# A change to a kernel

A Trainium2 kernel in raw Bass. Each change is traced through the code before it is run; then its result is given, and at the end why.

## The inputs

From the reference program:

~~~python
kernel_name = 'mk_audio_tower_d1_tok_audfeat768_r4_ad7947'
~~~

The reference program's inputs, by name, type and shape:

~~~text
x: float32 [32, 375, 192]
L0_tok_gamma: float32 [192]
L0_tok_beta: float32 [192]
L0_tok_w: float32 [192]
L0_tok_b: float32 [1]
L0_attn_w_qkv: float32 [192, 576]
L0_attn_b_qkv: float32 [576]
L0_attn_w_l: float32 [12, 12]
L0_attn_b_l: float32 [12]
L0_attn_w_w: float32 [12, 12]
L0_attn_b_w: float32 [12]
L0_attn_w_proj: float32 [192, 192]
L0_attn_b_proj: float32 [192]
L0_ffn_router_w: float32 [8, 192]
L0_ffn_Wg: float32 [8, 768, 192]
L0_ffn_Wu: float32 [8, 768, 192]
L0_ffn_Wd: float32 [8, 192, 768]
~~~

## The kernel

This version passes the check below. Parts that the changes do not touch are left out, as marked.

~~~python
import concourse.bass as bass
from concourse import mybir
from contextlib import ExitStack
F32 = mybir.dt.float32
F32R = mybir.dt.float32r
U32 = mybir.dt.uint32
I32 = mybir.dt.int32
ALU = mybir.AluOpType
ACT = mybir.ActivationFunctionType
AX = mybir.AxisListType
B, N, C = 32, 375, 192
KEEP = int(N * 0.7)
# ... lines 13 to 21 left out
TILE = 88
# ... lines 23 to 58 left out
T = B * KEEP
# ... lines 60 to 62 left out
SLOTS = -(-(E * REGION + (TILES + 2) * 128) // 128 ** 2) * 128 ** 2
# ... lines 64 to 67 left out
def build(nc, x, tok, early_w, late_w, WgT, WuT, WdT, out, xs, who, n_rows):
    outer = ExitStack()
    with outer:
        outer.enter_context(nc.allow_non_contiguous_dma(reason="biases and slot numbers"))
        def sem(name):
            return outer.enter_context(nc.semaphore(name))
        def alloc(ctx, name, shape, dt=F32, side=None):
            return ctx.enter_context(nc.sbuf_tensor(name, shape, dt, side=side))
# ... lines 76 to 102 left out
        att = ExitStack()
# ... lines 104 to 116 left out
        x_in = alloc(att, "x_in", [TILE, 3, XW])
        qs = alloc(att, "qs", [128, 2, QP])
        nobody = alloc(att, "nobody", [128, 128, 2], U32)
        blank = alloc(att, "blank", [128, DUP])
        xr = alloc(att, "xr", [NP, X_RING, TPP, XW])
        tokp = alloc(att, "tokp", [NP, sum(TOK.values())])
        gw = alloc(att, "gw", [NP, C])
        c0 = alloc(att, "c0", [NP, 1])
        c1 = alloc(att, "c1", [NP, 1])
        stats = alloc(att, "stats", [NP, TPP, 6])
        junk = alloc(att, "junk", [NP, 2, N])
        parts = alloc(att, "parts", [NP, TPP, C])
        dots = alloc(att, "dots", [NP, X_RING, TPP])
        score = alloc(att, "score", [NP, X_RING, TPP])
        sve = alloc(att, "sve", [NP, TPP])
        sra = alloc(att, "sra", [NP, TPP])
        srb = alloc(att, "srb", [NP, TPP])
        earlier = alloc(att, "earlier", [NP, TPP, N])
        row0 = alloc(att, "row0", [NP, B])
        sc_wide = alloc(att, "sc_wide", [NP, TPP, NP])
        above = alloc(att, "above", [NP, TPP])
        equal = alloc(att, "equal", [NP, TPP])
        place = alloc(att, "place", [NP, X_RING, TPP], U32)
        late = alloc(att, "late", [128, sum(LATE.values())], side="right")
        bqk = late[:, columns(LATE, "bqk")]
        wl = late[:, columns(LATE, "wl")].rearrange("p (j h) -> p j h", j=2)
        blr = late[:, columns(LATE, "blr")]
        mix = late[:, columns(LATE, "mix")]
        wp = late[:, columns(LATE, "wp")].rearrange("p (k c) -> p k c", k=QUADS)
        bp = late[0:TILE, columns(LATE, "bp")]
        rw = late[0:CH, columns(LATE, "rw")].rearrange("p (j e) -> p j e", j=2)
        half = alloc(att, "half", [128, 3], side="right")
        idc = alloc(att, "idc", [TILE, 3], side="right")
        nmax = alloc(att, "nmax", [128, RT], side="right")
        zsum = alloc(att, "zsum", [128, RT], side="right")
        rz = alloc(att, "rz", [128, RT], side="right")
        oT = alloc(att, "oT", [128, QUADS, KEEP], side="right")
        x_res = alloc(att, "x_res", [TILE, 3, C], side="right")
        hres = alloc(att, "hres", [TILE, 3, C], side="right")
        n2 = alloc(att, "n2", [TILE, 3, C], side="right")
        n2T = alloc(att, "n2T", [CH, 2, KEEP], side="right")
        st2 = alloc(att, "st2", [TILE, 3, 6], side="right")
        mv2 = alloc(att, "mv2", [TILE, 3, 2], side="right")
        ve = alloc(att, "ve", [TILE, 3], side="right")
        ra = alloc(att, "ra", [TILE, 3], side="right")
        rb = alloc(att, "rb", [TILE, 3], side="right")
        lg = alloc(att, "lg", [TILE, 3, E], side="right")
        mx = alloc(att, "mx", [TILE, 3, 8], side="right")
        ix = alloc(att, "ix", [TILE, 3, 8], U32, side="right")
        ixf = alloc(att, "ixf", [TILE, 3, 2], side="right")
        oh = alloc(att, "oh", [TILE, 2, 3, E], side="right")
        ohs = alloc(att, "ohs", [TILE, 3, E], side="right")
        dl = alloc(att, "dl", [TILE, 3], side="right")
        ed = alloc(att, "ed", [TILE, 3], side="right")
        ed1 = alloc(att, "ed1", [TILE, 3], side="right")
# ... lines 172 to 179 stand in the diff
        wg, wu = wgu[:, 0, :], wgu[:, 1, :]
        wd = alloc(ffn, "wd", [128, E * (F // 128) * C])
        hh = alloc(ffn, "hh", [128, 2, F])
        who_all = alloc(ffn, "who_all", [128, TILES * 2], U32)
        from_row = alloc(ffn, "from_row", [128, 2], U32)
        to_row = alloc(ffn, "to_row", [128, 2], U32)
        xg = alloc(ffn, "xg", [128, 2, DUP])
        x_hi = alloc(ffn, "x_hi", [128, 2, 2, 128], F32R)
        x_lo = alloc(ffn, "x_lo", [128, 2, 2, 128], F32R)
        sg = alloc(ffn, "sg", [128, F])
        hT = alloc(ffn, "hT", [128, F // 128, 128])
        yo = alloc(ffn, "yo", [128, 2, C])
        w3 = [w.rearrange("p (j e f) -> p j e f", j=3, e=E) for w in (wg, wu)]
        raw3 = [w.bitcast(F32) for w in w3]
        ffn.close()
        dve_passed, pool_passed = sem("dve_passed"), sem("pool_passed")
        pool_c = sem("pool_c")
        consts_ready = sem("consts_ready")
        x_loaded = [sem(f"x_loaded{i}") for i in range(X_RING)]
        tok_loaded = sem("tok_loaded")
        dve_prep, dve_stat, dve_rank, pool_sel = sem("dve_prep"), sem("dve_stat"), sem("dve_rank"), sem("pool_sel")
        dots_ready, score_ready = sem("dots_ready"), sem("score_ready")
        wide_ready, rows_ready, place_ready = sem("wide_ready"), sem("rows_ready"), sem("place_ready")
        scattered = [sem(f"scattered{i}") for i in range(X_RING)]
        w_loaded = sem("w_loaded")
        prep_ready = sem("prep_ready")
        x_in_loaded = sem("x_in_loaded")
        x_res_loaded, x_res_ready = sem("x_res_loaded"), sem("x_res_ready")
        hn_ready, hnT_psum, hnT_ready = sem("hn_ready"), sem("hnT_psum"), sem("hnT_ready")
        q_psum, qs_ready, k_psum, kT_ready = sem("q_psum"), sem("qs_ready"), sem("k_psum"), sem("kT_ready")
        v_psum, v_ready = sem("v_psum"), sem("v_ready")
        qh_hi, qh_lo = sem("qh_hi"), sem("qh_lo")
        bq_ready, q_full_ready = sem("bq_ready"), sem("q_full_ready")
        bl_hi, bl_ready = sem("bl_hi"), sem("bl_ready")
        w_hi_ready, w_lo_ready, hnT_hi, kT_hi = sem("w_hi_ready"), sem("w_lo_ready"), sem("hnT_hi"), sem("kT_hi")
        kT_again = sem("kT_again")
        s_psum, max_done = sem("s_psum"), sem("max_done")
        exp_done, rz_ready, wz_ready = sem("exp_done"), sem("rz_ready"), sem("wz_ready")
        t_psum, p_ready = sem("t_psum"), sem("p_ready")
        u_psum, oT_ready = sem("u_psum"), sem("oT_ready")
        proj_psum, hres_ready, n2_ready = sem("proj_psum"), sem("hres_ready"), sem("n2_ready")
        ve_ready, pool_norm = sem("ve_ready"), sem("pool_norm")
        n2T_psum, n2T_ready, router_psum = sem("n2T_psum"), sem("n2T_ready"), sem("router_psum")
        oh_ready, pos_psum, pos_used = sem("oh_ready"), sem("pos_psum"), sem("pos_used")
        dl_ready, ed_ready = sem("dl_ready"), sem("ed_ready")
        slots_ready, ids_sent = sem("slots_ready"), sem("ids_sent")
        blank_ready = sem("blank_ready")
        ids_zeroed = sem("ids_zeroed")
        dve_post, dve_route, dve_slot = sem("dve_post"), sem("dve_route"), sem("dve_slot")
        h_stored, n_stored = sem("h_stored"), sem("n_stored")
        att_over = sem("att_over")
        wd_loaded = sem("wd_loaded")
        raw_loaded = [[sem(f"{name}_loaded{e}") for e in range(E)] for name in ("gate", "up")]
        first_hi, rest_hi = sem("first_hi"), sem("rest_hi")
        first_split, rest_split = sem("first_split"), sem("rest_split")
        tab_cols, tab_psum = sem("tab_cols"), sem("tab_psum")
        x_hi_ready = sem("x_hi_ready")
        tab_ready = sem("tab_ready")
        dve_tab = sem("dve_tab")
        who_loaded = [sem(f"who_loaded{i}") for i in range(2)]
        index_ready = sem("index_ready")
        added = sem("added")
        xg_loaded = [sem(f"xg_loaded{i}") for i in range(2)]
        xgT_psum, x_lo_ready = sem("xgT_psum"), sem("x_lo_ready")
        gu_psum, silu_done, hh_ready = sem("gu_psum"), sem("silu_done"), sem("hh_ready")
        hT_psum, hT_ready, y_psum, y_ready = sem("hT_psum"), sem("hT_ready"), sem("y_psum"), sem("y_ready")
        block = outer.enter_context(nc.Block())
        class Chain:
            def __init__(self, eng, signal, per):
                self.eng, self.sem, self.per, self.n, self.base = eng, signal, per, 0, 0
            def start(self, n):
                self.base, self.n = n * self.per, 0
            def mark(self, ins):
                self.n += 1
                ins.then_inc(self.sem, 1)
            def sync(self, apart=None):
                if apart is not None:
                    wait_apart(self.eng, self.sem, self.base + self.n, apart)
                else:
                    self.eng.wait_ge(self.sem, self.base + self.n)
            def link(self, ins):
                self.mark(ins)
                self.sync()
            def end(self):
                assert self.n == self.per, (self.n, self.per)
        def wait_apart(eng, signal, value, passed):
            eng.wait_ge(signal, value)
            eng.sem_inc(passed, 1)
        def wait(eng, signal, value):
            if not isinstance(value, int) or value > 0:
                eng.wait_ge(signal, value)
        def batches(eng, body, between={}):
            for b in range(B):
                body(b, b % 2, b > 0, True, b < B - 1)
            body(B, B % 2, True, False, False, between)
        def batches_ahead(eng, body, between=None):
            for b in range(B):
                body(b, b % 2, b > 0, True, b < B - 1, b < B - 2)
            if between is not None:
                between()
            body(B, B % 2, True, False, False, False)
        def w_blocks(j):
            pairs = []
            for i in range(2):
                pairs.append((lambda w, c=i * DUP: w[:, c:c + CA], w_raw[:, j, i * C:i * C + CA]))
                pairs.append((lambda w, c=i * DUP + CA: w[:, c:c + 2 * CB].rearrange("p (a q) -> p a q", a=2),
                              w_raw[:, j, i * C + CA:i * C + C].unsqueeze(1).to_broadcast([128, 2, CB])))
            pairs.append((lambda w: w[:, 2 * DUP:2 * DUP + C], w_raw[:, j, 2 * C:3 * C]))
            return pairs
        def tok_rows(b, t):
            return bass.ds(b * KEEP + TILE * t, SIZES[t])
# ... lines 291 to 318 left out
        def _(sp):
            sp.sem_inc(h_stored, 32)
            sp.sem_inc(n_stored, 64)
            xv = x.rearrange("b (p t) c -> p b t c", t=TPP)
            def load_rows(s):
                sp.dma_start(xr[:, s % X_RING, :, 0:C], xv[:, s]).then_inc(x_loaded[s % X_RING], 16)
            load_rows(0)
            sp.dma_start(tokp[:], tok).then_inc(tok_loaded, 16)
            sp.wait_ge(x_loaded[0], 16)
            load_rows(1)
            sp.dma_start(early[:], early_w).then_inc(w_loaded, 16)
            load_rows(2)
            sp.dma_start(late[:], late_w).then_inc(w_loaded, 16)
            def load_x(b):
                sp.dma_start(x_in[:, 0:2, :], xs[bass.ds(b * N, 2 * TILE), :].rearrange("(t p) w -> p t w", p=TILE)).then_inc(x_in_loaded, 16)
                sp.dma_start(x_in[0:SIZES[2], 2, :], xs[bass.ds(b * N + 2 * TILE, SIZES[2]), :]).then_inc(x_in_loaded, 16)
            def load_res(b):
                sp.dma_start(x_res[:, 0:2, :], xs[bass.ds(b * N, 2 * TILE), 0:C].rearrange("(t p) w -> p t w", p=TILE)).then_inc(x_res_loaded, 16)
                sp.dma_start(x_res[0:SIZES[2], 2, :], xs[bass.ds(b * N + 2 * TILE, SIZES[2]), 0:C]).then_inc(x_res_loaded, 16)
            def store(b):
                sp.wait_ge(hres_ready, b + 1)
                sp.dma_start(out[bass.ds(b * KEEP, 2 * TILE), :].rearrange("(t p) w -> p t w", p=TILE), hres[:, 0:2, :]).then_inc(h_stored, 16)
                sp.dma_start(out[tok_rows(b, 2), :], hres[0:SIZES[2], 2, :]).then_inc(h_stored, 16)
                sp.wait_ge(n2_ready, b + 1)
                for c, src in ((slice(0, C), slice(0, C)), (slice(C, DUP), slice(CA, C))):
                    sp.dma_start(n_rows[bass.ds(b * KEEP, 2 * TILE), c].rearrange("(t p) w -> p t w", p=TILE), n2[:, 0:2, src]).then_inc(n_stored, 16)
                    sp.dma_start(n_rows[tok_rows(b, 2), c], n2[0:SIZES[2], 2, src]).then_inc(n_stored, 16)
            def chosen(s):
                sp.wait_ge(scattered[s % X_RING], 16 * TPP * (s // X_RING + 1))
            chosen(0)
            load_x(0)
            load_rows(X_RING)
            chosen(1)
            sp.wait_ge(hn_ready, 1)
            load_x(1)
            load_rows(X_RING + 1)
            sp.wait_ge(blank_ready, 1)
            for k in range(BLANKS):
                sp.dma_start(who.rearrange("(k p n) o -> k p n o", p=128, n=128)[k], nobody[:]).then_inc(ids_zeroed, 16)
            sp.dma_start(n_rows[T:T + 128, :], blank[:]).then_inc(ids_zeroed, 16)
            sp.dma_start(out[T:T + 128, :], blank[:, 0:C]).then_inc(ids_zeroed, 16)
            def body(b, odd, prev, this, nxt, nxt2):
                if nxt2:
                    chosen(b + 2)
                    sp.wait_ge(hn_ready, b + 2)
                    load_x(b + 2)
                if b + 2 + X_RING < B:
                    load_rows(b + 2 + X_RING)
                if prev:
                    store(b - 1)
                if this:
                    load_res(b)
            def load_weights(experts):
                for e in experts:
                    for k in range(2):
                        src = (WgT, WuT)[k][:, e * 2 * F:(e + 1) * 2 * F].rearrange("p (j f) -> p j f", j=2)
                        sp.dma_start(raw3[k][:, 1:3, e, :], src).then_inc(raw_loaded[k][e], 16)
            def heads_over():
                sp.wait_ge(u_psum, 2 * QUADS * B)
                sp.wait_ge(ids_zeroed, 16 * (BLANKS + 2))
                load_weights(range(0, E // 2))
            batches_ahead(sp, body, heads_over)
            load_weights(range(E // 2, E))
            sp.dma_start(wd[:], WdT).then_inc(wd_loaded, 16)
            sp.wait_ge(att_over, 4)
            sp.wait_ge(n_stored, 64 * B + 64)
            sp.wait_ge(h_stored, 32 * B + 32)
            sp.wait_ge(tab_ready, 1)
            sp.wait_ge(ids_sent, 16 * 6 * B)
            def load_who(i, s, n):
                at = sp.value_load(tile_at[0:1, bass.ds(i, 1)], min_val=0, max_val=SLOTS - 128)
                if not isinstance(n, int):
                    sp.wait_ge(who_loaded[s], 16 * n)
                sp.dma_start(who_all[:, bass.ds(2 * i, 2)], who[bass.ds(at, 128), :]).then_inc(who_loaded[s], 16)
            for s in range(2):
                load_who(s, s, 0)
            with sp.Fori(1, TILES // 2) as n:
                for s in range(2):
                    load_who(2 * n + s, s, n)
            sp.wait_ge(added, 16 * TILES)
        @block.gpsimd
        def _(pool):
            ch = Chain(pool, pool_c, 0)
            ch.link(pool.memset(ident[:], 0.0))
            ch.link(pool.affine_select(out=ident[:], in_=ident[:], compare_op=ALU.not_equal, fill=1.0, base=0,
                                       pattern=[[-1, 128]], channel_multiplier=1))
            ch.link(pool.memset(half[:], -0.5))
            ch.link(pool.memset(earlier[:], 1.0))
            for t in range(TPP):
                ch.link(pool.affine_select(out=earlier[:, t, :].rearrange("p (a q) -> p a q", a=TPP),
                                           in_=earlier[:, t, :].rearrange("p (a q) -> p a q", a=TPP),
                                           compare_op=ALU.is_gt, fill=0.0, base=t,
                                           pattern=[[-1, TPP], [-TPP, NP]], channel_multiplier=TPP))
            ch.link(pool.iota(row0[:], pattern=[[N, B]], base=0, channel_multiplier=0,
                              allow_small_or_imprecise_dtypes=True))
            pool.sem_inc(consts_ready, 1)
            sel_c = Chain(pool, pool_sel, 8)
            def sel_score(s):
                c = sel_c
                c.start(s)
                rstd = xr[:, s % X_RING, :, C + 1]
                wait_apart(pool, dots_ready, s + 1, pool_passed)
                c.link(pool.tensor_scalar(sve[:], rstd, EPS, None, ALU.add))
                c.link(pool.tensor_tensor(sra[:], sve[:], half[0:NP, :], ALU.pow))
                c.link(pool.tensor_tensor(srb[:], sra[:], sra[:], ALU.mult))
                c.mark(pool.tensor_tensor(srb[:], srb[:], sve[:], ALU.mult))
                c.sync(pool_passed)
                c.link(pool.tensor_scalar(srb[:], srb[:], -0.5, 0.5, ALU.mult, ALU.add))
                c.link(pool.tensor_tensor(srb[:], srb[:], sra[:], ALU.mult))
                c.link(pool.tensor_tensor(rstd, srb[:], sra[:], ALU.add))
                c.mark(pool.tensor_tensor(score[:, s % X_RING], dots[:, s % X_RING], rstd, ALU.mult))
                c.sync(pool_passed)
                pool.tensor_scalar(score[:, s % X_RING], score[:, s % X_RING], c0[:, 0:1], None, ALU.add).then_inc(score_ready, 1)
                pool.wait_ge(score_ready, s + 1)
                c.end()
            def scatter(s):
                wait_apart(pool, place_ready, s + 1, pool_passed)
                for t in range(TPP):
                    pool.indirect_dma_start(out=xs, out_offset=bass.IndirectOffsetOnAxis(ap=place[:, s % X_RING, t:t + 1], axis=0),
                                            in_=xr[:, s % X_RING, t, :], in_offset=None).then_inc(scattered[s % X_RING], 16)
            sel_score(0)
            ch.link(pool.memset(qs[:], 0.0))
            ch.link(pool.memset(zsum[:], 1.0))
            ch.link(pool.memset(rz[:], 1.0))
            scatter(0)
            pool.sem_inc(prep_ready, 1)
            for s in range(1, AHEAD):
                sel_score(s)
            scatter(1)
            def route_consts():
# ... lines 449 to 461 left out
                ch.link(pool.iota(idc[:], pattern=[[TILE, 3]], base=0, channel_multiplier=1,
# ... lines 463 to 470 left out
                ch.link(pool.iota(tix[:], pattern=[[1, 3]], base=-1, channel_multiplier=2,
                                  allow_small_or_imprecise_dtypes=True))
                for n in range(3):
                    ch.link(pool.memset(octal[:, n:n + 1], float(8 ** n)))
                ch.link(pool.memset(sign[0:CB, :], 1.0))
                ch.link(pool.memset(sign[CB:CA, :], -1.0))
                ch.link(pool.memset(kept[0:CB, :], 0.0))
                ch.link(pool.memset(kept[CB:CA, :], 1.0))
                ch.link(pool.memset(upto8[:], 1.0))
                ch.link(pool.affine_select(out=upto8[:], in_=upto8[:], compare_op=ALU.is_ge, fill=0.0, base=0,
                                           pattern=[[1, E], [-1, E]], channel_multiplier=0))
                pool.sem_inc(consts_ready, 1)
            def q_scaled(b, g):
                k = b * NG + g
                wait(pool, qh_lo, 2 * (k - Q_RING + 1))
                n = tiles_of(g)
                for j in range(2):
                    pool.tensor_tensor(q_full[:, k % Q_RING, j, 0:n * ROWS].rearrange("p (r h q) -> p r h q", r=n, h=H),
                                       qs[:, j, GT * QT * g:GT * QT * g + QT * n].rearrange("p (r q) -> p r q", r=n).unsqueeze(2).to_broadcast([128, n, H, QT]),
                                       wl[:, j, :].unsqueeze(1).unsqueeze(3).to_broadcast([128, n, H, QT]),
                                       ALU.mult).then_inc(q_full_ready, 1)
                pool.wait_ge(q_full_ready, 2 * k + 2)
            def k_again(b, odd):
                wait_apart(pool, kT_hi, b + 1, pool_passed)
                par = odd * 4 * KEEP
                pool.tensor_copy(kT[0:CB, par + 3 * KEEP:par + 4 * KEEP], kT[0:CB, par + 2 * KEEP:par + 3 * KEEP]).then_inc(kT_again, 1)
                pool.wait_ge(kT_again, b + 1)
            def residual(b):
                pool.wait_ge(x_res_loaded, 32 * b + 32)
                for t in range(3):
                    n = SIZES[t]
                    ins = pool.tensor_tensor(x_res[0:n, t, :], x_res[0:n, t, :], bp[0:n, :], ALU.add)
                ins.then_inc(x_res_ready, 1)
                pool.wait_ge(x_res_ready, b + 1)
            def normalize(b):
                c = norm_c
                c.start(b)
                wait_apart(pool, ve_ready, b + 1, pool_passed)
                c.link(pool.tensor_scalar(ve[:], mv2[:, :, 1], EPS, None, ALU.add))
                c.link(pool.tensor_tensor(ra[:], ve[:], half[0:TILE, :], ALU.pow))
                c.link(pool.tensor_tensor(rb[:], ra[:], ra[:], ALU.mult))
                c.mark(pool.tensor_tensor(rb[:], rb[:], ve[:], ALU.mult))
                c.sync(pool_passed)
                c.link(pool.tensor_scalar(rb[:], rb[:], -0.5, 0.5, ALU.mult, ALU.add))
                c.link(pool.tensor_tensor(rb[:], rb[:], ra[:], ALU.mult))
                c.link(pool.tensor_tensor(rb[:], rb[:], ra[:], ALU.add))
                wait(pool, n2T_psum, b)
                wait_apart(pool, n_stored, 64 * b + 64, pool_passed)
                for t in range(3):
                    ins = pool.tensor_scalar(n2[:, t, :], hres[:, t, :], mv2[:, t, 0:1], rb[:, t:t + 1], ALU.subtract, ALU.mult)
                ins.then_inc(n2_ready, 1)
                pool.wait_ge(n2_ready, b + 1)
                c.end()
            def send_ids(b, first, count):
                wait_apart(pool, slots_ready, b + 1, pool_passed)
# ... lines 526 to 533 stand in the diff
                if sent:
                    pool.wait_ge(slots_ready, b - 1)
                if prev and this:
                    q_scaled(b, 3)
                if prev:
                    residual(b - 1)
                if sent:
                    send_ids(b - 2, 0, 2)
                if nxt:
                    pool.wait_ge(qs_ready, b + 2)
                    q_scaled(b + 1, 0)
                if b + AHEAD < B:
                    sel_score(b + AHEAD)
                if nxt:
                    k_again(b + 1, 1 - odd)
                    q_scaled(b + 1, 1)
                if prev:
                    normalize(b - 1)
                if nxt:
                    q_scaled(b + 1, 2)
                if b + AHEAD < B:
                    scatter(b + AHEAD)
                if sent:
                    send_ids(b - 2, 2, 4)
                if b == 1:
                    pool.wait_ge(ids_zeroed, 16 * (BLANKS + 2))
            pool.wait_ge(w_loaded, 32)
            pool.wait_ge(qs_ready, 1)
            q_scaled(0, 0)
            k_again(0, 0)
            q_scaled(0, 1)
            scatter(2)
            for g in range(2, NG):
                q_scaled(0, g)
            route_consts()
            later_consts()
            batches_ahead(pool, body)
            send_ids(B - 1, 0, 6)
            pool.wait_ge(ids_sent, 16 * 6 * B)
            pool.sem_inc(att_over, 1)
            pool.wait_ge(att_over, 4)
            def gather(i, s, n):
                pool.wait_ge(who_loaded[s], 16 * n + 16)
                wait(pool, xgT_psum, i - 1)
                pool.tensor_copy(from_row[:, s:s + 1], who_all[:, bass.ds(2 * i, 1)]).then_inc(index_ready, 1)
            def gather_go(i, s, n):
                pool.indirect_dma_start(out=xg[:, s, :], out_offset=None, in_=n_rows,
                                        in_offset=bass.IndirectOffsetOnAxis(ap=from_row[:, s:s + 1], axis=0)).then_inc(xg_loaded[s], 16)
            def add(i, s):
                wait(pool, added, 16 * i)
                pool.tensor_copy(to_row[:, s:s + 1], who_all[:, bass.ds(2 * i, 1)]).then_inc(index_ready, 1)
            def add_go(i, s):
                pool.indirect_dma_start(out=out, out_offset=bass.IndirectOffsetOnAxis(ap=to_row[:, s:s + 1], axis=0),
                                        in_=yo[:, s, :], in_offset=None, compute_op=ALU.add).then_inc(added, 16)
            def step(i, s, n):
                gather(i, s, n)
                wait_apart(pool, index_ready, 2 * i - 2, pool_passed)
                gather_go(i, s, n)
                add(i - 3, 1 - s)
                pool.wait_ge(index_ready, 2 * i - 1)
                wait_apart(pool, y_ready, i - 2, pool_passed)
                add_go(i - 3, 1 - s)
            for i in range(3):
                gather(i, i % 2, i // 2)
                wait_apart(pool, index_ready, i + 1, pool_passed)
                gather_go(i, i % 2, i // 2)
            step(3, 1, 1)
            with pool.Fori(2, TILES // 2) as n:
                for s in range(2):
                    step(2 * n + s, s, n)
            for i in range(TILES - 3, TILES):
                add(i, i % 2)
                pool.wait_ge(index_ready, TILES + i + 1)
                wait_apart(pool, y_ready, i + 1, pool_passed)
                add_go(i, i % 2)
        @block.scalar
        def _(act):
            def wide(s):
                act.wait_ge(score_ready, s + 1)
                wait(act, rows_ready, s)
                nc.scalar.activation(sc_wide[:], score[:, s % X_RING].unsqueeze(2).to_broadcast([NP, TPP, NP]), ACT.Copy).then_inc(wide_ready, 1)
            def hnT_out(b):
                act.wait_ge(hnT_psum, b + 1)
                for j in range(2):
                    ins = nc.scalar.activation(hnT[:, 2 * j, :], bank[6 + j][:, 0:KEEP], ACT.Copy)
                ins.then_inc(hnT_hi, 1)
            def q_out(b):
                act.wait_ge(q_psum, b + 1)
                wait(act, q_full_ready, 2 * NG * b)
                for j in range(2):
                    ins = nc.scalar.activation(qs[:, j, 0:KEEP], bank[6 + j][:, 0:KEEP], ACT.Identity, bias=bqk[:, j:j + 1], scale=SCALE)
                ins.then_inc(qs_ready, 1)
            def k_out(b, odd):
                act.wait_ge(k_psum, b + 1)
                for j in range(2):
                    ins = nc.scalar.activation(kT[:, odd * 4 * KEEP + 2 * j * KEEP:odd * 4 * KEEP + (2 * j + 1) * KEEP], bank[6 + j][:, 0:KEEP],
# ... lines 630 to 636 left out
            def q_hi(b, g, j):
# ... lines 638 to 640 left out
                wait(act, s_psum, (b - 1) * RT + GT * g + tiles_of(g))
                nc.scalar.activation(qh[:, 2 * j, g * GW:g * GW + n], q_full[:, k % Q_RING, j, 0:n], ACT.Copy).then_inc(qh_hi, 1)
            def exp_out(b, r):
                act.wait_ge(max_done, b * RT + r + 1)
                wait(act, t_psum, b * RT + r - P_RING + 1)
                nc.scalar.activation(prob[0:ROWS, (b * RT + r) % P_RING, 0:KEEP], score_bank(r)[0:ROWS, 0:KEEP], ACT.Exp,
                                     bias=nmax[0:ROWS, r:r + 1], accum_out=zsum[0:ROWS, r:r + 1]).then_inc(exp_done, 1)
            def mix_scaled(b, r):
                act.wait_ge(rz_ready, b * RT + r + 1)
                wait(act, t_psum, b * RT + r - Z_RING + 1)
                nc.scalar.activation(wz[:, (b * RT + r) % Z_RING, :], mix, ACT.Copy, scale=rz[:, r:r + 1]).then_inc(wz_ready, 1)
            def p_out(b, r):
                n, half = queries_of(r), half_of(r)
                act.wait_ge(t_psum, b * RT + r + 1)
                if r == HALVES[half][0]:
                    wait(act, u_psum, QUADS * (2 * (b - 1) + half + 1))
# ... lines 657 to 662 left out
            def body(b, odd, prev, this, nxt, between={}):
                for r in range(RT):
# ... lines 665 to 672 left out
                    if b + AHEAD < B and r == WIDE:
# ... lines 674 to 696 left out
            for row in BL_ROWS:
                ins = nc.scalar.activation(qh[row:row + 1, 3, :].rearrange("p (r h q) -> p r h q", r=RT, h=H),
                                           blr[row:row + 1, :].unsqueeze(1).unsqueeze(3).to_broadcast([1, RT, H, QT]), ACT.Copy)
# ... lines 700 to 705 left out
            def round_weights(experts):
                for e in experts:
                    for k in range(2):
                        act.wait_ge(raw_loaded[k][e], 16)
                        nc.scalar.activation(w3[k][:, 0, e, :], raw3[k][:, 1, e, :], ACT.Copy).then_inc(first_hi, 1)
                        wait(act, rest_split, 2 * e + k - 1)
                        nc.scalar.activation(hh[:, k, :].bitcast(F32R), raw3[k][:, 2, e, :], ACT.Copy, scale=sign[:, 0:1]).then_inc(rest_hi, 1)
            batches(act, body, {N2T: lambda: round_weights((0, 1)), ROUTE + 3: lambda: round_weights((2,))})
            act.wait_ge(ed_ready, B)
# ... lines 715 to 718 left out
            def x_hi_out(i, s):
                act.wait_ge(xgT_psum, i + 1)
                wait(act, gu_psum, PARTS * (i - 1))
                nc.scalar.activation(x_hi[:, s], bank[6][:, 0:256].rearrange("p (j q) -> p j q", j=2), ACT.Copy).then_inc(x_hi_ready, 1)
            def gate(i, k):
                act.wait_ge(gu_psum, PARTS * i + k + 1)
                wait(act, hh_ready, PARTS * (i - 1) + k + 1)
                nc.scalar.activation(sg[:, k * PF:(k + 1) * PF], bank[k][:, 0:PF], ACT.Silu).then_inc(silu_done, 1)
            def hT_out(i):
                act.wait_ge(hT_psum, i + 1)
                wait(act, y_psum, i)
# ... lines 730 to 750 left out
        def _(pe):
# ... lines 752 to 757 left out
            def hnT_in(b):
                pe.wait_ge(hn_ready, b + 1)
                wait(pe, pos_used, b - 1)
# ... lines 761 to 781 left out
            def scores(b, r, odd):
# ... lines 783 to 786 left out
                wait(pe, exp_done, b * RT + r - 2)
# ... lines 788 to 792 left out
            def mix_turn(b, r):
                n = queries_of(r)
                pe.wait_ge(wz_ready, b * RT + r + 1)
                wait(pe, p_ready, b * RT + r - 1)
# ... lines 797 to 801 left out
            def av(b, p, s, odd):
# ... lines 803 to 805 left out
                if s == 0:
                    wait(pe, oT_ready, 2 * b + p)
# ... lines 808 to 839 left out
            def body(b, odd, prev, this, nxt, between={}):
                for r in range(RT):
# ... lines 842 to 847 left out
                    if b + AHEAD < B and r == TURN:
                        wait(pe, oT_ready, 2 * b)
                        turn_scores(b + AHEAD, VALUES)
                    if b + AHEAD < B and r == AV[0]:
# ... lines 852 to 898 left out
            pe.wait_ge(pos_psum, B)
# ... lines 900 to 909 left out
            def x_turn(i, s, n):
                pe.wait_ge(xg_loaded[s], 16 * n + 16)
                wait(pe, x_lo_ready, i)
# ... lines 913 to 915 left out
            def gate_up(i, s, k, at):
                pe.wait_ge(x_lo_ready, i + 1)
                wait(pe, hh_ready, PARTS * (i - 1) + k + 1)
                products = ((x_hi[:, s, 0], 0), (x_lo[:, s, 0], 0), (x_hi[:, s, 0], 1), (x_hi[:, s, 1], 2), (x_lo[:, s, 1], 2))
                for n, (xT, tile) in enumerate(products):
                    ins = pe.matmul(bank[k][:, 0:2 * PF].rearrange("p (w f) -> p w f", w=2), xT,
                                    wgu[:, :, bass.ds(at * F + tile * E * F + k * PF, PF)],
                                    start=(n == 0), stop=(n == len(products) - 1))
                ins.then_inc(gu_psum, 1)
            def h_turn(i, s):
                pe.wait_ge(hh_ready, PARTS * i + PARTS)
                wait(pe, hT_ready, i)
# ... lines 928 to 930 left out
            def down(i, at):
                pe.wait_ge(hT_ready, i + 1)
                wait(pe, y_ready, i)
                for c in range(F // 128):
                    ins = pe.matmul(bank[7][:, 0:C], hT[:, c, :], wd[:, bass.ds(at * (F // 128 * C) + c * C, C)],
                                    start=(c == 0), stop=(c == F // 128 - 1))
                ins.then_inc(y_psum, 1)
            def experts(n):
                three = pe.value_load(pair_e[0:1, bass.ds(n, 1)], min_val=0, max_val=E ** 3 - 1)
# ... lines 940 to 961 left out
        def _(dve):
# ... lines 963 to 982 left out
            def row_dots(s):
                stat_c.sync()
                wait(dve, dots_ready, s)
# ... lines 986 to 992 left out
            def count_above(s, t, at):
                if t == 0:
                    rank_c.start(s)
                    wait(dve, place_ready, s)
# ... lines 997 to 1008 left out
            def hn_make(b):
                wait(dve, hnT_psum, b)
# ... lines 1011 to 1037 left out
            def v_out(b, odd):
                dve.wait_ge(v_psum, b + 1)
                wait(dve, u_psum, 2 * QUADS * (b - 1))
# ... lines 1041 to 1051 left out
            def oT_out(b, p):
                first, count, at, n = HALVES[p]
                dve.wait_ge(u_psum, QUADS * (2 * b + p + 1))
                wait(dve, proj_psum, b)
                dve.tensor_copy(oT[:, :, at:at + n], bank[VALUES][:, 0:QUADS * n].rearrange("p (k q) -> p k q", k=QUADS)).then_inc(oT_ready, 1)
            post_c = Chain(dve, dve_post, 6)
            route_c = Chain(dve, dve_route, 16)
            slot_c = Chain(dve, dve_slot, 9)
            def hres_out(b):
                c = post_c
                c.start(b)
                dve.wait_ge(proj_psum, b + 1)
                dve.wait_ge(x_res_ready, b + 1)
                dve.wait_ge(h_stored, 32 * b + 32)
                for t in range(3):
                    n = SIZES[t]
                    ins = dve.tensor_tensor(hres[0:n, t, :], bank[6 + t // 2][0:n, (t % 2) * C:(t % 2) * C + C], x_res[0:n, t, :], ALU.add)
                ins.then_inc(hres_ready, 1)
            def norm_out(b):
                c = post_c
                dve.wait_ge(hres_ready, b + 1)
                for t in range(3):
                    c.mark(dve.bn_stats(st2[:, t, :], hres[:, t, :]))
                c.sync(dve_passed)
                for t in range(3):
                    c.mark(dve.bn_aggr(mv2[:, t, :], st2[:, t, :]))
                c.sync()
                dve.sem_inc(ve_ready, 1)
                c.end()
            def route_out(b):
                c = route_c
                c.start(b)
                dve.wait_ge(router_psum, b + 1)
                dve.tensor_copy(lg[:, 0:2, :], bank[6][0:TILE, 0:2 * E].rearrange("p (t e) -> p t e", t=2))
                c.mark(dve.tensor_copy(lg[0:SIZES[2], 2, :], bank[6][0:SIZES[2], 2 * E:3 * E]))
                c.sync(dve_passed)
                for t in range(3):
                    c.mark(dve.max(mx[:, t, :], lg[:, t, :]))
            def route_rank(b):
                c = route_c
                c.sync(dve_passed)
                for t in range(3):
                    c.mark(dve.max_index(ix[:, t, :], mx[:, t, :], lg[:, t, :]))
                c.link(dve.tensor_tensor(dl[:], mx[:, :, 1], mx[:, :, 0], ALU.subtract))
                dve.sem_inc(dl_ready, 1)
                c.mark(dve.tensor_copy(ixf[:], ix[:, :, 0:2]))
            def route_hot(b):
                c = route_c
                c.sync()
                for k in range(2):
                    c.mark(dve.tensor_tensor(oh[:, k], iota8[:], ixf[:, :, k:k + 1].to_broadcast([TILE, 3, E]), ALU.is_equal))
                c.sync()
                c.link(dve.tensor_tensor(ohs[:], oh[:, 0], oh[:, 1], ALU.add))
                c.link(dve.tensor_tensor(ohs[:], ohs[:], valid[:], ALU.mult))
                dve.sem_inc(oh_ready, 1)
            def route_weights(b):
# ... lines 1108 to 1115 stand in the diff
            def slot_out(b):
                c = slot_c
                c.start(b)
                dve.wait_ge(pos_psum, b + 1)
                pre_, tot = bank[7][0:TILE, 0:3 * E].rearrange("p (t e) -> p t e", t=3), bank[7][0:TILE, 3 * E:6 * E]
                for t in range(3):
                    c.mark(dve.tensor_tensor(pos[:, t, :], pre_[:, t, :], run[:], ALU.add))
                    c.link(dve.tensor_tensor(run[:], tot[:, E * t:E * t + E], run[:], ALU.add))
                dve.sem_inc(pos_used, 1)
            def slot_pick(b):
# ... lines 1126 to 1133 stand in the diff
                for r in range(RT):
                    if r in between:
                        between[r]()
                    if this:
                        row_max(b, r)
                    for bb, q in lagging(b, r, 1, prev, this):
                        row_recip(bb, q)
                    for bb, p in values_over(b, r, prev, this):
                        oT_out(bb, p)
                    if nxt and r == HNT + 1:
                        hnT_lo(b + 1)
                    if b + AHEAD < B and r == STATS:
                        row_stats(b + AHEAD)
                    if b + AHEAD < B and r == MEANS:
                        row_means(b + AHEAD)
                    if b + AHEAD < B and r == DOTS:
                        row_dots(b + AHEAD)
                    for i, at in enumerate(RANK):
                        if b + AHEAD < B and r == at:
                            (count_above, count_equal)[i % 2](b + AHEAD, i // 2, VALUES)
                    if b + AHEAD < B and r == RANK[-1]:
                        find_place(b + AHEAD)
                    if nxt and r == KK + 1:
                        k_lo(b + 1, 1 - odd)
                    for bb, g, j in halves(b, r, 1, nxt, this, prev):
                        q_lo(bb, g, j)
                    if prev and r == PROJ + 1:
                        if b == 1:
                            dve.wait_ge(consts_ready, 2)
                        hres_out(b - 1)
                    if prev and r == PROJ + 2:
                        norm_out(b - 1)
                    if nxt and r == VV + 1:
                        v_out(b + 1, 1 - odd)
                    if b + 2 < B and r == HN:
                        hn_make(b + 2)
                    if prev and r == ROUTE + 1:
                        route_out(b - 1)
                    if prev and r == ROUTE + 2:
                        route_rank(b - 1)
                    if prev and r == ROUTE + 3:
                        route_hot(b - 1)
                    if prev and r == ROUTE + 5:
                        route_weights(b - 1)
                    if prev and r == POS + 1:
                        slot_out(b - 1)
                    if prev and r == POS + 2:
                        slot_pick(b - 1)
            def choose(s):
                for t in range(TPP):
                    count_above(s, t, (*TURNED, VALUES)[s])
                    count_equal(s, t, (*TURNED, VALUES)[s])
                find_place(s)
            def first_rows(s):
# ... lines 1188 to 1216 left out
            dve.tensor_tensor(qh[low:low + 1, 3, :].rearrange("p (r h q) -> p r h q", r=RT, h=H),
                              blr[low:low + 1, :].unsqueeze(1).unsqueeze(3).to_broadcast([1, RT, H, QT]),
# ... lines 1219 to 1234 left out
            dve.wait_ge(slots_ready, B)
# ... lines 1236 to 1243 left out
            L(dve.tensor_tensor(sums[:], upto8[:], cntf[0:PAIRS, :].unsqueeze(1).to_broadcast([PAIRS, E, E]), ALU.mult))
            L(dve.tensor_reduce(upto[:], sums[:], AX.X, ALU.add))
            L(dve.tensor_tensor(ge[:], tix[:].unsqueeze(2).to_broadcast([PAIRS, 3, E]),
                                upto[:].unsqueeze(1).to_broadcast([PAIRS, 3, E]), ALU.is_ge))
# ... lines 1248 to 1250 left out
            L(dve.tensor_tensor(ge[:], ge[:], jump[0:PAIRS, :].unsqueeze(1).to_broadcast([PAIRS, 3, E]), ALU.mult))
# ... lines 1252 to 1265 left out
            def mult(i, s, k):
                dve.wait_ge(silu_done, PARTS * i + k + 1)
                wait(dve, hT_psum, i - 1)
                dve.tensor_tensor(hh[:, s, k * PF:(k + 1) * PF], sg[:, k * PF:(k + 1) * PF], bank[k][:, PF:2 * PF], ALU.mult).then_inc(hh_ready, 1)
            def y_out(i, s, n):
                dve.wait_ge(y_psum, i + 1)
                dve.wait_ge(who_loaded[s], 16 * n + 16)
                wait(dve, added, 16 * i - 16)
                dve.tensor_scalar(yo[:, s, :], bank[7][:, 0:C], who_all[:, bass.ds(2 * i + 1, 1)].bitcast(F32), None, ALU.mult).then_inc(y_ready, 1)
# ... lines 1275 to 1291 left out
def kernel(x, L0_tok_gamma, L0_tok_beta, L0_tok_w, L0_tok_b, L0_attn_w_qkv, L0_attn_b_qkv, L0_attn_w_l,
# ... lines 1293 to 1297 left out
    def up(w):
        rows = np.asarray(w).reshape(E, F, C).transpose(2, 0, 1)
        last = rows[CA:C]
        return np.stack([rows[0:CA], np.concatenate([last, last])], axis=2).reshape(128, -1)
# ... lines 1302 to 1304 left out
    def halved(rows):
        return np.stack([rows[0:CA], np.concatenate([rows[CA:C], rows[CA:C]])], axis=1)
# ... lines 1307 to 1317 left out
    late = {"bqk": halved(b_qkv[0:2 * C].reshape(2, C).T).transpose(0, 2, 1), "wl": halved(np.repeat(w_l, D, axis=0)),
            "blr": everywhere(L0_attn_b_l), "mix": mixing, "wp": projecting, "bp": everywhere(L0_attn_b_proj), "rw": routing}
    arrays = {
        "x": x, "tok": np.concatenate([everywhere(a)[0:NP] for a in (L0_tok_gamma, L0_tok_beta, L0_tok_w, L0_tok_b)], axis=1),
        "early_w": np.concatenate([early[n].reshape(128, -1) for n in EARLY], axis=1),
        "late_w": np.concatenate([late[n].reshape(128, -1) for n in LATE], axis=1),
# ... lines 1324 to 1329 left out
    xs = nc.dram_tensor("xs", (B * N, XW), F32, kind="Internal").ap()
    who = nc.dram_tensor("who", (SLOTS, 2), U32, kind="Internal").ap()
    n_rows = nc.dram_tensor("n_rows", (T + 128, DUP), F32, kind="Internal").ap()
    build(nc, *ins, out, xs, who, n_rows)
    r = run_bass_kernel_spmd(nc, [arrays], core_ids=[0])
    return r.results[0]["out"][:T].reshape(B, KEEP, C)
~~~

## The check

Each version is built for the chip and then run in the instruction-level simulator with its race detector on. The run must end, and the outputs must be finite and agree with the reference within bounds. A version can fail by a data race, a semaphore race, a deadlock, NaN or inf, wrong values, a read of memory that it has not written, or a refusal by the build. The simulator fills memory that was never written with NaN and refuses most reads of bytes that still belong to an earlier tile. The race detector takes semaphore waits and drains, with what follows from them, as order. Queue order serves between TensorE's matmuls and transposes, except in the row-tile case below; on another engine it does not order a compute instruction's write after an earlier compute instruction's read, whatever the distance. It also counts as data races, when nothing orders them, two engines on one PSUM bank and 32-partition quadrant, reads included; two matmuls from different row tiles of one tiling mode into one bank and quadrant; and two Pool instructions in which different Q7 cores both read or both write the same 16 partitions, the cores being counted from each operand's start partition. A wait on an engine's compute instruction covers its earlier compute instructions. Most reads of SBUF or PSUM bytes last written under another tensor's name are refused, padding included.

## Change 1, to the kernel above

~~~diff
--- before.py
+++ after.py
@@ -172,8 +172,8 @@
         pos = alloc(att, "pos", [TILE, 3, E], side="right")
         posm = alloc(att, "posm", [TILE, 2, 3, E], side="right")
         slots = alloc(att, "slots", [TILE, 3, 2], side="right")
-        slot_u = alloc(att, "slot_u", [TILE, 2, 3], U32, side="right")
-        who_out = alloc(att, "who_out", [TILE, 2, 3, 2], U32, side="right")
+        slot_u = alloc(att, "slot_u", [TILE, 2, 2, 3], U32, side="right")
+        who_out = alloc(att, "who_out", [TILE, 2, 2, 3, 2], U32, side="right")
         att.close()
         ffn = ExitStack()
         wgu = alloc(ffn, "wgu", [128, 2, 3 * E * F], F32R)
@@ -526,8 +526,8 @@
                 for i in range(first, first + count):
                     t, k = i // 2, i % 2
                     n = SIZES[t]
-                    pool.indirect_dma_start(out=who, out_offset=bass.IndirectOffsetOnAxis(ap=slot_u[0:n, k, t:t + 1], axis=0),
-                                            in_=who_out[0:n, k, t, :], in_offset=None).then_inc(ids_sent, 16)
+                    pool.indirect_dma_start(out=who, out_offset=bass.IndirectOffsetOnAxis(ap=slot_u[0:n, b % 2, k, t:t + 1], axis=0),
+                                            in_=who_out[0:n, b % 2, k, t, :], in_offset=None).then_inc(ids_sent, 16)
             norm_c = Chain(pool, pool_norm, 7)
             def body(b, odd, prev, this, nxt, nxt2):
                 sent = b >= 2
@@ -1108,8 +1108,8 @@
                 c = route_c
                 dve.wait_ge(ed_ready, b + 1)
                 c.link(dve.tensor_scalar(ed1[:], ed[:], 1.0, None, ALU.add))
-                wait(dve, ids_sent, 16 * 6 * b)
-                weights = who_out[:].bitcast(F32)
+                wait(dve, ids_sent, 16 * 6 * (b - 1))
+                weights = who_out[:, b % 2].bitcast(F32)
                 c.link(dve.reciprocal(weights[:, 0, :, 1], ed1[:]))
                 c.link(dve.tensor_tensor(weights[:, 1, :, 1], ed[:], weights[:, 0, :, 1], ALU.mult))
                 c.end()
@@ -1126,8 +1126,8 @@
                 c = slot_c
                 c.link(dve.tensor_tensor(posm[:], oh[:], pos[:].unsqueeze(1).to_broadcast([TILE, 2, 3, E]), ALU.mult))
                 c.link(dve.tensor_reduce(slots[:].rearrange("p t k -> p k t"), posm[:], AX.X, ALU.add))
-                dve.tensor_copy(slot_u[:], slots[:].rearrange("p t k -> p k t"))
-                c.link(dve.tensor_copy(who_out[:, :, :, 0], idc[:].unsqueeze(1).to_broadcast([TILE, 2, 3])))
+                dve.tensor_copy(slot_u[:, b % 2], slots[:].rearrange("p t k -> p k t"))
+                c.link(dve.tensor_copy(who_out[:, b % 2, :, :, 0], idc[:].unsqueeze(1).to_broadcast([TILE, 2, 3])))
                 dve.tensor_scalar(idc[:], idc[:], float(KEEP), None, ALU.add).then_inc(slots_ready, 1)
                 c.end()
             def body(b, odd, prev, this, nxt, between={}):
~~~

### Trace

1. Hunks in order.
 - Allocation: `slot_u` grows from [88,2,3] to [88,2,2,3] U32, and `who_out` from [88,2,3,2] to [88,2,2,3,2], both on the right side.
 - `send_ids`: both the offset AP and the source AP gain the index `b % 2`.
 - `route_weights`: the wait on `ids_sent` drops from `16 * 6 * b` to `16 * 6 * (b - 1)`, and the weights go to half `b % 2`.
 - `slot_pick`: `slot_u` and column 0 of `who_out` are written in half `b % 2`.
 - No PSUM bank changes and no semaphore is added.

2. Space and shapes. `slot_u` goes from 24 to 48 bytes per partition and `who_out` from 48 to 96, a growth of 72 bytes. The total cannot be formed from the printed lines, and the growth is small. `slot_u[:, b % 2]` is [88,2,3], matching `slots[:].rearrange("p t k -> p k t")`. `who_out[:, b % 2, :, :, 0]` is [88,2,3], matching the broadcast of `idc`. `weights[:, 0, :, 1]` on the bitcast half is [88,3], matching `ed1`. The DMA source `who_out[0:n, b % 2, k, t, :]` is [n,2], contiguous, and the offset is [n,1]. All these forms keep their partition in dim 0. Legal.

3. Is each half written before its first read? `send_ids(0)` reads half 0. `route_weights(0)` writes column 1 for k = 0 and 1, and `slot_pick(0)` writes column 0 and `slot_u`. `send_ids(1)` reads half 1, written by the same functions with b = 1. In the VectorE body, `route_weights(b - 1)` stands at ROUTE+5 and `slot_pick(b - 1)` at POS+2; `slots_ready` is raised by the `idc` update after the copies. A wait on an engine's compute instruction covers its earlier compute instructions, so `wait_apart(pool, slots_ready, b + 1, pool_passed)` covers both columns. Every half is filled first.

4. The rewritten wait, first trips. `wait` skips values that are not positive.
 - m=0: value -96, skipped; half 0 is untouched so far.
 - m=1: value 0, skipped; half 1 is untouched so far.
 - m=2: value 96; half 0 was read by the six DMAs of `send_ids(0)`.
 - m=3: value 192; half 1 was read by `send_ids(1)`.
 - m=31: value 2880, meant to cover batches 0 to 29.
 The counts fit the intention: the batch two back must be finished before its half is reused.

5. Can 96 be reached without batch 0 being complete? Every DMA of every batch does `.then_inc(ids_sent, 16)` on the one semaphore. The question is which DMAs may be in flight when VectorE waits in `route_weights(2)`, which is in VectorE body 3.
 Pool body 2 issues `send_ids(0, 0, 2)` and `send_ids(0, 2, 4)`. Pool body 3 issues `send_ids(1, 0, 2)` after `slots_ready` reaches 2. That was raised by `slot_pick(1)` in VectorE body 2, whose own `route_weights(1)` waited for nothing on `ids_sent`. So nothing requires batch 0's transfers to be over before batch 1's first two are issued.

6. Must batch 1's first two be issued before the wait of m=2? In Pool body 3, `send_ids(b - 2, 0, 2)` comes before `normalize(b - 1)`, which is `normalize(2)`. That raises `n2_ready` to 3, which the router work of batch 2 depends on through `n2T` (the PE lines are left out, but `router_psum` follows the normalized rows). `route_out(2)` waits for `router_psum`, and `route_weights(2)` follows it. So at VectorE's wait at least eight DMAs are already issued: six of batch 0 and two of batch 1, which can give up to 128. The remaining four of batch 1 are not held back by this wait either, so up to 192 is possible.
 A threshold of 96 can thus be met by, for example, four DMAs of batch 0 and two of batch 1, with two reads of half 0 outstanding.

7. Does some other line order batch 0's completions before batch 1's increments? Printed waits on `ids_sent` are in `route_weights`, in Pool after the last batch (`16 * 6 * B`) and in SP near the end. Within Pool bodies 2 and 3 the waits are on `slots_ready`, `q_full_ready`, `qs_ready`, `score_ready`, `kT_hi`, `ve_ready`, `x_res_ready`, `n_stored`, `place_ready` and `n2_ready`. None of them is raised by a completion of `send_ids`. The wait on `ids_zeroed` covers the blanking DMAs only.
 Could the Pool queue itself order them? The Trainium skill's DMA page says that descriptors on one engine are pipelined, that nothing orders DMAs across the 16 engines, and that two DMAs in flight sharing one semaphore can let the later one's early completions fill an earlier count. Queue order does not close this.

8. The old value for contrast: before the change m=2 waited for 192, which is every DMA of batches 0 and 1. Batch 2 cannot be sent before `slot_pick(2)`, so all twelve had to be complete. The new value leaves up to six later DMAs able to substitute. A middle trip, m=16: wait 1440 for batches 0 to 14. Batch 15's first two are issued and batch 14 is not proven complete, since `route_weights(15)` waited for batches 0 to 13 at best. The last trip, m=31, has the same shape.

9. The consequence on data: after the ambiguous wait, `dve.reciprocal(weights[:, 0, :, 1], ed1[:])` writes half 0 while a batch 0 DMA may still read it. `slot_pick(2)` then rewrites `slot_u` half 0 likewise. That is a write after an unordered read, met only after the wait itself.

10. Remaining places. `idc` is read and updated on VectorE only, as before. `ids_sent` at the end still needs 96*32 = 3072, all increments, so the FFN stage is safe. No cycle arises, because the wait is only weaker. The chain counts of `route_c` and `slot_c` are unaltered.

11. Weighing: shapes, fill order and end waits hold. The certain fault is the wait for 96 on `ids_sent` in `route_weights(2)`, which increments of two batches in flight can meet. It is independent of timing and comes ahead of the possible data race on `who_out` half 0. The forecast is a semaphore race.

Verdict before the run: it fails with a semaphore race (chance of passing: 5 in 100).

### Result

The version failed with a semaphore race.

~~~text
SemaphoreRace: DVE (I-30493) waits for semaphore $168 ids_sent >= 96, which can be met by Pool (I-1087) (incremented it to 48), Pool (I-1090) (incremented it to 64), Pool (I-1093) (incremented it to 80), Pool (I-1096) (incremented it to 96) and also by Pool (I-1193) (incremented it to 144), Pool (I-1196) (incremented it to 160), Pool (I-1199) (incremented it to 176), Pool (I-1202) (incremented it to 192): on hardware the wait may pass after either.
~~~

## Trying a fix

Steps 5 to 7 found this fault. VectorE's `ids_sent >= 96` in `route_weights(2)` can be met by batch 0's increments up to 96 or by batch 1's up to 192. Each half needs its own count, with Pool's and SP's end waits covering both.

~~~diff
--- before.py
+++ after.py
@@ -223,5 +223,5 @@
         oh_ready, pos_psum, pos_used = sem("oh_ready"), sem("pos_psum"), sem("pos_used")
         dl_ready, ed_ready = sem("dl_ready"), sem("ed_ready")
-        slots_ready, ids_sent = sem("slots_ready"), sem("ids_sent")
+        slots_ready, ids_sent = sem("slots_ready"), [sem(f"ids_sent{i}") for i in range(2)]
         blank_ready = sem("blank_ready")
         ids_zeroed = sem("ids_zeroed")
@@ -385,5 +385,6 @@
             sp.wait_ge(h_stored, 32 * B + 32)
             sp.wait_ge(tab_ready, 1)
-            sp.wait_ge(ids_sent, 16 * 6 * B)
+            for i in range(2):
+                sp.wait_ge(ids_sent[i], 16 * 3 * B)
             def load_who(i, s, n):
                 at = sp.value_load(tile_at[0:1, bass.ds(i, 1)], min_val=0, max_val=SLOTS - 128)
@@ -528,5 +529,5 @@
                     n = SIZES[t]
                     pool.indirect_dma_start(out=who, out_offset=bass.IndirectOffsetOnAxis(ap=slot_u[0:n, b % 2, k, t:t + 1], axis=0),
-                                            in_=who_out[0:n, b % 2, k, t, :], in_offset=None).then_inc(ids_sent, 16)
+                                            in_=who_out[0:n, b % 2, k, t, :], in_offset=None).then_inc(ids_sent[b % 2], 16)
             norm_c = Chain(pool, pool_norm, 7)
             def body(b, odd, prev, this, nxt, nxt2):
@@ -570,5 +571,6 @@
             batches_ahead(pool, body)
             send_ids(B - 1, 0, 6)
-            pool.wait_ge(ids_sent, 16 * 6 * B)
+            for i in range(2):
+                pool.wait_ge(ids_sent[i], 16 * 3 * B)
             pool.sem_inc(att_over, 1)
             pool.wait_ge(att_over, 4)
@@ -1109,5 +1111,5 @@
                 dve.wait_ge(ed_ready, b + 1)
                 c.link(dve.tensor_scalar(ed1[:], ed[:], 1.0, None, ALU.add))
-                wait(dve, ids_sent, 16 * 6 * (b - 1))
+                wait(dve, ids_sent[b % 2], 16 * 6 * (b // 2))
                 weights = who_out[:, b % 2].bitcast(F32)
                 c.link(dve.reciprocal(weights[:, 0, :, 1], ed1[:]))
~~~

At batch b the wait is for 96 * (b // 2) on its half's semaphore, exactly all earlier batches of that parity. Batch b's own sends follow `slots_ready` and hence this wait, so they cannot fill the count. Each half ends at 96 * 16 = 1536, which is 16 * 3 * B. The risks are one more semaphore, a left-out use of `ids_sent`, or an order that the old wait supplied. None is visible, so a pass is likely. Chance of passing: 88 in 100.

The patched version passed the check.

The pass confirms that each parity's count now proves its earlier batches complete; the patched version was not run on a chip. The patch cures the fault and keeps both halves and the relaxed wait, giving up only one more semaphore. It guessed that no left-out line uses `ids_sent`, and the build and run agree. Neither the end waits in SP and Pool nor any other hunk was tested alone.

## Why change 1 failed

The deciding rule is that a count proves particular DMAs complete only if no later DMA can supply its increments. It is in the message, and the Trainium skill's DMA page agrees. Before the change, `16 * 6 * b` required every DMA of batches 0 to b - 1, and batch b could not be sent before `slot_pick(b)`. A chip could overwrite `who_out` or `slot_u` while batch 0 is still being read (not run).

The trace in hindsight. The forecast of the change's result was right. Step 6 decided it: batch 1's DMAs can be in flight at the wait for 96. Recounted, 96 at m = 2, 192 at m = 3, 1440 at m = 16 and 2880 at m = 31 all hold. Step 10's "`idc` is read and updated on VectorE only" leaves out that Pool writes it first with `pool.iota(idc[:]`; no harm follows. Step 6's example uses batch 1's first two DMAs, whereas the message names the increments to 144 through 192, so that example is unconfirmed; the step did also admit the remaining four. It leaned on left-out PE lines for the path to `router_psum`. Step 9's overwrite of half 0 was not reported; the patched version removes it, since its wait proves batch 0 complete. Step 7's list of the waits in Pool bodies 2 and 3 is incomplete: it omits `dots_ready`, `x_res_loaded`, `kT_again`, `qh_lo`, `n2T_psum` and the chain semaphores; no completion of `send_ids` raises any of these either, so its conclusion stands. The result agrees with step 7 that queue order does not close the gap.

To carry over. When a buffer is doubled and a wait on DMA completions is relaxed by one batch, check whether the next batch's DMAs can raise the same semaphore before the wait has passed, without being ordered after the completions that it counts. If they can, one cure is to give each half its own semaphore.
